# A change to a kernel

A Trainium2 kernel in Tile for eight cores. Each change is traced through the code before it is run; then its result is given, and at the end why.

## The inputs

From the reference program:

~~~python
kernel_name = 'mk_seq_postln_d1_jaxref_r8_97627a'
~~~

The reference program's inputs, by name, type and shape, before any split over the cores:

~~~text
L0_attn_x: bfloat16 [4, 512, 256]
L0_attn_Wq: bfloat16 [256, 512]
L0_attn_Wk: bfloat16 [256, 128]
L0_attn_Wv: bfloat16 [256, 128]
L0_attn_Wo: bfloat16 [512, 256]
L0_attn_lambda_q1: bfloat16 [16]
L0_attn_lambda_k1: bfloat16 [16]
L0_attn_lambda_q2: bfloat16 [16]
L0_attn_lambda_k2: bfloat16 [16]
L0_attn_gn_w: bfloat16 [512]
L0_attn_gn_b: bfloat16 [512]
L0_ffn_router_w: bfloat16 [8, 256]
L0_ffn_w_gate_up: bfloat16 [8, 256, 1024]
L0_ffn_w_down: bfloat16 [8, 512, 256]
L0_ffn_shared_gate_up: bfloat16 [256, 1024]
L0_ffn_shared_down: bfloat16 [512, 256]
~~~

## The kernel

This version passes the check below. Parts that the changes do not touch are left out, as marked.

~~~python
import ml_dtypes
import numpy as np
import concourse.bass as bass
import concourse.tile as tile
from concourse import mybir
from concourse.libnrt import PhysicalAddress, logical_to_physical_core_id
from concourse.replica_groups import get_dma_mask_from_physical
AF = mybir.ActivationFunctionType
OP = mybir.AluOpType
F32 = mybir.dt.float32
F16 = mybir.dt.float16
BF = mybir.dt.bfloat16
AX = mybir.AxisListType
ALL = [list(range(8))]
EPS = 1e-5
SAFE = 1600.0
CAP = 64
YW = 144
def input_shard_spec():
    return {
        "L0_attn_x": (("core_a", "core_b"), None, None),
        "L0_attn_Wq": (None, "hbm"),
        "L0_attn_Wk": (None, "hbm"),
        "L0_attn_Wv": (None, "hbm"),
        "L0_attn_Wo": ("hbm", None),
        "L0_attn_gn_w": ("hbm",),
        "L0_attn_gn_b": ("hbm",),
    }
def _route(arm, r):
    base = arm.logical - arm.logical % 8
    peer = PhysicalAddress.from_phys(logical_to_physical_core_id(base + r, arm.node_id_4), node_id=arm.node_id_4)
    mask = get_dma_mask_from_physical(arm.pa.phys, peer.phys)
    return dict(pid=peer.pnc, routing_id=peer.rid, dma_engine_mask=mask)
def _consts():
    inv = 1.0 / 10000.0 ** (np.arange(0, 16, 2, dtype=np.float64) / 16)
    ang = np.arange(512)[None, :] * inv[np.arange(16) // 2][:, None]
    cos = np.cos(ang)
    sin = np.sin(ang) * np.where(np.arange(16) % 2 == 0, -1.0, 1.0)[:, None]
    tq = np.concatenate([np.concatenate([cos, sin], 0)] * 4, 0)
    sel = np.zeros((4, 128, 128))
    for tm in range(4):
        for p in range(128):
            for h in range(2):
                sel[tm, tm * 32 + h * 16 + p % 16, p] = 1
    eye = np.eye(128)
    ustrict = np.triu(np.ones((128, 128)), 1)
    iota = np.tile(np.arange(512)[None, :], (128, 1))
    e64 = np.tile(np.concatenate([64.0 * np.tile(np.arange(8.0), 2), np.zeros(8)])[None, :], (128, 1))
    pp = np.arange(128)[:, None]
    mj = np.arange(8)[None, :]
    hq = (pp // 32 == mj % 4) * (pp % 32 // 16 == mj // 4)
    hk = (pp // 32 == np.arange(4)[None, :]) * (pp % 32 < 16)
    h = np.concatenate([tq] + [sel[i] for i in range(4)] + [hq, hk, np.ones((128, 128)), eye, ustrict, iota, e64], 1)
    p = np.arange(128)
    blk = (p[:, None] // 32 == p[None, :] // 32) / 32.0
    f = np.concatenate(
        [blk, blk / 512.0, np.tile(np.arange(8.0)[None, :], (128, 1)), np.ones((128, 128)), np.tile([[0.0, EPS]], (128, 1))], 1
    )
    z = np.zeros((128, 128))
    hx = np.concatenate([np.eye(128) * 0.5, z, z, np.eye(128) * 0.5], 1)
    return h.astype(np.float16), f.astype(np.float32), hx.astype(ml_dtypes.bfloat16)
def kernel(tc, ins, outs):
    nc = tc.nc
    V, S, G, T = nc.vector, nc.scalar, nc.gpsimd, nc.tensor
    I = {k.replace("L0_", ""): v for k, v in ins.items()}
# ... lines 66 to 70 left out
    HW = h_np.shape[1]
    FW = f_np.shape[1]
    POOL = [mybir.EngineType.Pool]
    ENG = [mybir.EngineType.PE, mybir.EngineType.Activation, mybir.EngineType.DVE, mybir.EngineType.Pool]
    with (
        tc.sbuf_pool(name="w", bufs=1) as W,
        tc.sbuf_pool(name="ptp", bufs=1) as PTP,
        tc.sbuf_pool(name="wk", bufs=2) as K,
        tc.psum_pool(name="ps", bufs=1) as PS,
    ):
        def S2(shape, dt, name):
            return PS.tile(shape, dt, name=name, tag="s", bufs=2)
        def O1(shape, dt, name):
            return PS.tile(shape, dt, name=name, tag="o", bufs=3)
        xs = W.tile([128, 4, 256], BF, name="xs")
        eye_b = W.tile([128, 128], BF, name="eye_b")
        ch = W.tile([128, HW], F16, name="ch")
        cf = W.tile([128, FW], F32, name="cf")
        hx = W.tile([128, 2, 272], BF, name="hx")
        wcat = W.tile([128, 2, 272], F16, name="wcat")
        wq = W.tile([128, 2, 256], BF, name="wq")
        wqx = W.tile([128, 2, 2, 2, 4, 2, 16], BF, name="wqx")
        wk = W.tile([128, 2, 64], BF, name="wk")
        wkx = W.tile([128, 2, 4, 2, 16], BF, name="wkx")
        wv = W.tile([128, 2, 64], BF, name="wv")
        wo = W.tile([128, 2, 256], BF, name="wo")
        gw = W.tile([128, 2], BF, name="gw")
        gb = W.tile([128, 2], BF, name="gb")
        lamt = W.tile([128, 4, 16], BF, name="lamt")
        rw8 = W.tile([8, 256], BF, name="rw8")
        sgu = W.tile([128, 2, 1024], BF, name="sgu")
        sdn = W.tile([128, 4, 256], BF, name="sdn")
        wgua = W.tile([128, 8, 2, 1024], BF, name="wgua")
        wdna = W.tile([128, 8, 4, 256], BF, name="wdna")
        wgu = [wgua[:, e] for e in range(8)]
        wdn = [wdna[:, e] for e in range(8)]
        every = W.tile([128, 8, 512], BF, name="every")
        done = W.tile([128, 8, 2], BF, name="done")
        junk = W.tile([128, 512], BF, name="junk")
        junk1 = W.tile([128, 2], F32, name="junk1")
        with tc.manual_schedule(engines={mybir.EngineType.PE, mybir.EngineType.Activation, mybir.EngineType.DVE, mybir.EngineType.Pool}):
# ... lines 112 to 122 left out
            ones_b = W.tile([128, 128], BF, name="ones_b")
            V.memset(ones_b[:], 1.0)
            mhalf = W.tile([128, 2], F32, name="mhalf")
# ... lines 126 to 157 left out
            wps = PS.tile([128, 512], F32, name="wps", tag="warm", bufs=1)
            def warm(n, cols=512):
                for _ in range(n):
                    T.matmul(wps[:, 0:cols], lhsT=junk[:, 0:128], rhs=junk[:, 0:cols], start=True, stop=True)
            warm(6)
            xT = W.tile([128, 2, 512], BF, name="xT")
            xTp = [O1([128, 512], BF, f"xTp{k}") for k in range(2)]
            for t in range(4):
                for k in range(2):
                    T.transpose(xTp[k][:, t * 128 : t * 128 + 128], xs[:, t, k * 128 : k * 128 + 128], eye_b[:])
            warm(2)
            src = wk[:].rearrange("p k (g d) -> p k g d", d=16)
            src2 = wk[:].rearrange("p k (g i two) -> p k g i two", two=2, i=8)
# ... lines 171 to 184 left out
            G.memset(every[:, 4:8, :], 0.0)
            kp = O1([128, 512], F32, "kp")
            for k in range(2):
                T.matmul(kp[:], lhsT=wkx[:, k].rearrange("p g h c -> p (g h c)"), rhs=xT[:, k, :], start=k == 0, stop=k == 1)
            km = W.tile([128, 512], F16, name="km")
            qall = W.tile([128, 4, 512], F16, name="qall")
            qa = [qall[:, 2 * t : 2 * t + 2, :] for t in range(2)]
            kall = W.tile([128, 4, 512], F16, name="kall")
            kr = [kall[:, 2 * t : 2 * t + 2, :] for t in range(2)]
            def qmm(t, m):
                qp = O1([128, 512], F32, "qp")
                for k in range(2):
                    T.matmul(qp[:], lhsT=wqx[:, k, t, m].rearrange("p j h d -> p (j h d)"), rhs=xT[:, k, :], start=k == 0, stop=k == 1)
                return qp
            def kproj(t, m, sg=None):
                krp = O1([128, 512], F32, "krp")
                T.matmul(krp[:], lhsT=sel[t * 2 + m], rhs=km[:], start=True, stop=True)
                if sg is None:
                    S.copy(kr[t][:, m, :], krp[:])
                else:
                    V.tensor_scalar(kr[t][:, m, :], krp[:], sg, None, op0=OP.mult)
            amax = W.tile([128, 3], F32, name="amax")
            sgm = W.tile([128, 2], F32, name="sgm")
            bx = W.tile([128, 2], F32, name="bx")
            kn = W.tile([128, 4], F32, name="kn")
            bm = W.tile([128, 20], BF, name="bm")
            def qraw(t, tile):
                for k in range(2):
                    T.matmul(tile, lhsT=wq[:, k, t * 128 : t * 128 + 128], rhs=xT[:, k, :], start=k == 0, stop=k == 1)
            def absmax(i, tile):
                V.tensor_reduce(amax[:, i : i + 1], tile, axis=AX.X, op=OP.max, apply_absolute_value=True)
            def masked(i):
                lo, n = ((0, 4), (4, 8), (12, 8))[i]
                am = amax[:, i : i + 1]
                V.scalar_tensor_tensor(bm[:, lo : lo + n], hmask[:, 8:12] if i == 0 else hmask[:, 0:8], am, am.to_broadcast([128, n]), op0=OP.mult, op1=OP.mult)
            def bound(lo, hi):
                bp = O1([128, 12], F32, "bp")
                T.matmul(bp[:, 0 : hi - lo], lhsT=ones_b[:], rhs=bm[:, lo:hi], start=True, stop=True)
                return bp
            def sigma(bp, t):
                if t == 0:
                    V.tensor_copy(kn[:], bp[:, 0:4])
                pr = K.tile([128, 2, 4], F32, name="pr")
                q0 = 4 if t == 0 else 0
                V.tensor_tensor_reduce(
                    pr[:], bp[:, q0 : q0 + 8].rearrange("p (m j) -> p m j", m=2), kn[:, 2 * t : 2 * t + 2].unsqueeze(2).to_broadcast([128, 2, 4]),
                    1.0, 0.0, OP.mult, OP.max, bx[:, t : t + 1],
                )
                V.tensor_scalar(sgm[:, t : t + 1], bx[:, t : t + 1], SAFE, None, op0=OP.is_le)
            bps = {}
            qp00 = qmm(0, 0)
            qr0 = S2([128, 2, 512], F32, "qr0")
            V.tensor_tensor(km[:], kp[:], tq, op=OP.mult)
            V.tensor_tensor(qa[0][:, 0, :], qp00[:], tq, op=OP.mult)
            qraw(0, qr0[:, 0, :])
            kproj(0, 0)
            warm(1)
            absmax(0, kp[:])
            qp01 = qmm(0, 1)
# ... lines 244 to 247 left out
            lp = W.tile([128, 2, 16], F32, name="lp")
            ls = W.tile([128, 2], F32, name="ls")
            le = W.tile([128, 2], F32, name="le")
            nlam = W.tile([128, 1], F32, name="nlam")
            lv = lamt[:].rearrange("p (a b) c -> p a b c", b=2)
            va = W.tile([128, 4, 4, 33], F16, name="va")
            va5 = va[:].rearrange("p k (t m) d -> p k t m d", m=2)
            def vproj():
                V.memset(va[:, :, :, 32:33], 1.0)
                vp = O1([128, 4, 2, 32], F32, "vp")
                for t in range(4):
                    for k in range(2):
# ... lines 260 to 267 left out
            def lam_v():
                V.scalar_tensor_tensor(nlam[:], le[:, 1:2], -0.2, le[:, 0:1], op0=OP.add, op1=OP.subtract)
                V.tensor_scalar(va5[:, :, :, 1, 0:32], va5[:, :, :, 0, 0:32], nlam[:], None, op0=OP.mult)
            def lam_dve():
                V.tensor_tensor(lp[:], lv[:, :, 0, :], lv[:, :, 1, :], op=OP.mult)
                V.reduce_sum(ls[:], lp[:], axis=AX.X)
            def lam_exp():
                S.activation(le[:], ls[:], AF.Exp)
            pt = {}
            late = []
            def clamp():
                p, pf, v, pat = late.pop(0)
                V.tensor_scalar(p[:], pf[:], 60000.0, None, op0=OP.min)
                G.affine_select(out=v, in_=v, pattern=pat, compare_op=OP.is_ge, fill=0.0, base=0, channel_multiplier=-1)
            def scores(t, jp, kind, m):
                first = t == 0 and m == 0 and jp == 0 and kind != "C"
                st = S2([128, 2, 512], F32, "st")
                p = PTP.tile([128, 2, 512], F16, name=f"pt{t}{jp}{kind}{m}")
                pt[t, jp, kind, m] = p
# ... lines 287 to 290 left out
                else:
                    parts = [(0, 2, 256, 256, 0), (1, 2, 256, 256, 256)]
                for mm, kt, q0, n, c0 in parts:
                    for jj in range(2):
                        r = 32 * (2 * jp + jj)
                        T.matmul(
                            st[:, jj, c0 : c0 + n],
                            lhsT=kr[t][r : r + 32, mm, kt * 128 : kt * 128 + 128],
                            rhs=qa[t][r : r + 32, mm, q0 : q0 + n],
                            start=True,
                            stop=True,
                        )
                if kind == "A":
                    v = p[:, :, 0:128]
                    pat = [[0, 2], [1, 128]]
                elif kind == "B":
                    v = p[:].rearrange("p j (s c) -> p j s c", c=128)[:, :, 0:4:3, :]
                    pat = [[0, 2], [0, 2], [1, 128]]
                else:
                    v = p[:].rearrange("p j (s c) -> p j s c", c=256)[:, :, :, 0:128]
                    pat = [[0, 2], [0, 2], [1, 128]]
                if first:
                    pf = PTP.tile([128, 2, 512], F32, name=f"pf{kind}")
                    S.activation(pf[:], st[:], AF.Exp, scale=0.25)
                    late.append((p, pf, v, pat))
                    return
                S.activation(p[:], st[:], AF.Exp, scale=0.25)
                G.affine_select(out=v, in_=v, pattern=pat, compare_op=OP.is_ge, fill=0.0, base=0, channel_multiplier=-1)
            def pv(t, jp, m):
                o = O1([128, 2, 4, 33], F32, "o")
                A, B, C = pt[t, jp, "A", m], pt[t, jp, "B", m], pt[t, jp, "C", 0]
                for jj in range(2):
                    for q in range(4):
                        order = [kt for kt in (2, 1, 3, 0) if kt <= q] if m == 1 else list(range(q + 1))
                        for i, kt in enumerate(order):
                            if kt == 0:
                                l = A[:, jj, q * 128 : q * 128 + 128]
                            elif kt == 1:
                                l = B[:, jj, (q - 1) * 128 : q * 128]
                            elif kt == 2:
                                l = C[:, jj, m * 256 + (q - 2) * 128 : m * 256 + (q - 1) * 128]
                            else:
                                l = B[:, jj, 384:512]
                            T.matmul(o[:, jj, q, :], lhsT=l, rhs=va[:, kt, 2 * t + m, :], start=i == 0, stop=i == q)
                r = K.tile([128, 2, 4], F32, name="r")
                V.reciprocal(r[:], o[:, :, :, 32])
                d = W.tile([128, 4, 2, 32], F16, name=f"d{t}{jp}{m}")
                V.tensor_tensor(
                    d[:].rearrange("p q j d -> p j q d"), o[:, :, :, 0:32], r[:].unsqueeze(3).to_broadcast([128, 2, 4, 32]), op=OP.mult
                )
                return d
            gw8 = W.tile([128, 2], F32, name="gw8")
            gb8 = W.tile([128, 2], F32, name="gb8")
            on = W.tile([128, 2, 512], F16, name="on")
            tps = {}
            def otrans(t, jp, d0, d1):
                if (t, jp) == (1, 1):
                    tps[t, 64] = [(O1([128, 256], F32, "tpa"), 0, 256), (O1([128, 256], F32, "tpb"), 256, 512)]
                elif jp == 0:
                    tps[t, 0] = [(O1([128, 512], F32, "tp"), 0, 512)]
                lo = 64 * jp
                for tp, c0, c1 in tps.get((t, lo), tps[t, 0]):
                    for q in range(c0 // 128, c1 // 128):
                        for i, d in enumerate((d0, d1)):
                            T.matmul(
                                tp[lo : lo + 64, q * 128 - c0 : q * 128 + 128 - c0],
                                lhsT=d[:, q].rearrange("p a b -> p (a b)"),
                                rhs=eye_h,
                                start=i == 0,
                                stop=i == 1,
                            )
            gst = {}
            def gn_stats(t, lo, hi):
                parts = tps[t, lo]
                n = len(parts)
                st = K.tile([128, 2], F32, name="gst")
                gst[t, lo] = st
                bs = K.tile([128, 2, 6], F32, name="bs")
                mv = K.tile([128, 2], F32, name="mv")
                for i, (tp, c0, c1) in enumerate(parts):
                    V.bn_stats(bs[lo:hi, i, :], tp[lo:hi, :])
                V.bn_aggr(mv[lo:hi, :], bs[lo:hi, 0:n].rearrange("p a b -> p (a b)"))
                V.scalar_tensor_tensor(st[lo:hi, 1:2], mv[lo:hi, 0:1], mv[lo:hi, 0:1], mv[lo:hi, 1:2], op0=OP.mult, op1=OP.add)
                V.tensor_scalar(st[lo:hi, 0:1], mv[lo:hi, 0:1], -1.0, None, op0=OP.mult)
            def gn_apply(t, lo, hi):
                hp = wps[:, 0:2] if lo else O1([128, 2], F32, "hp")
                T.matmul(hp[lo:hi, :], lhsT=blk[lo:hi, lo:hi], rhs=gst[t, lo][lo:hi, :], start=True, stop=True)
                hs = K.tile([128, 2], F32, name="hs")
                V.tensor_tensor(hs[lo:hi, :], hp[lo:hi, :], epsrow[lo:hi, :], op=OP.add)
                pm = K.tile([128, 1], F32, name="pm")
                V.tensor_scalar(pm[lo:hi, :], hp[lo:hi, 0:1], -1.0, None, op0=OP.mult)
                nv = K.tile([128, 4], F32, name="nv")
                V.scalar_tensor_tensor(nv[lo:hi, 0:1], hs[lo:hi, 0:1], pm[lo:hi, :], hs[lo:hi, 1:2], op0=OP.mult, op1=OP.add)
                G.tensor_tensor(nv[lo:hi, 1:2], nv[lo:hi, 0:1], mhalf[lo:hi, 0:1], op=OP.pow)
                gst[t, lo, "s"] = hs, nv
            def gn_apply2(t, lo, hi, *engines):
                hs, nv = gst[t, lo, "s"]
                V.tensor_tensor(nv[lo:hi, 2:3], nv[lo:hi, 1:2], gw8[lo:hi, t : t + 1], op=OP.mult)
                V.scalar_tensor_tensor(nv[lo:hi, 3:4], hs[lo:hi, 0:1], nv[lo:hi, 2:3], gb8[lo:hi, t : t + 1], op0=OP.mult, op1=OP.add)
                sc, bi = nv[lo:hi, 2:3], nv[lo:hi, 3:4]
                for (tp, c0, c1), eng in zip(tps[t, lo], engines):
                    if eng is S:
                        S.activation(on[lo:hi, t, c0:c1], tp[lo:hi, :], AF.Identity, scale=sc, bias=bi)
                    else:
                        V.tensor_scalar(on[lo:hi, t, c0:c1], tp[lo:hi, :], sc, bi, op0=OP.mult, op1=OP.add)
            rc = W.tile([8, 256], F32, name="rc")
            rs1 = W.tile([8, 1], F32, name="rs1")
            rhl = W.tile([8, 2, 256], BF, name="rhl")
            rwT = W.tile([128, 2, 2, 8], BF, name="rwT")
            woT = W.tile([128, 2, 256], BF, name="woT")
            def router_a():
                V.reduce_sum(rs1[:], rw8[:], axis=AX.X)
                V.tensor_scalar(rs1[:], rs1[:], 1.0 / 256, None, op0=OP.mult)
                G.tensor_scalar(rc[:], rw8[:], rs1[:], None, op0=OP.subtract)
                G.tensor_copy(rhl[:, 0, :], rc[:])
                G.tensor_tensor(rhl[:, 1, :], rc[:], rhl[:, 0, :], op=OP.subtract)
            def gn_affine():
                G.tensor_scalar(gw8[:], gw[:], 0.8, None, op0=OP.mult)
                G.tensor_scalar(gb8[:], gb[:], 0.8, None, op0=OP.mult)
                G.tensor_copy(wcat[:, :, 0:256], wo[:])
            def router_w():
                wp = O1([128, 2, 256], BF, "wp")
                for k in range(2):
                    for c in range(2):
                        T.transpose(wp[:, k, c * 128 : c * 128 + 128], wo[:, c, k * 128 : k * 128 + 128], eye_b[:])
                V.tensor_copy(woT[:], wp[:])
            def router_b():
                rp = O1([128, 2, 2, 8], BF, "rp")
                for p in range(2):
                    for k in range(2):
                        T.transpose(rp[:, k, p, :], rhl[:, p, k * 128 : k * 128 + 128], eye_b[0:8, 0:8])
                V.tensor_copy(rwT[:], rp[:])
                V.tensor_scalar(hx[:, :, 256:272], rwT[:].rearrange("p k a b -> p k (a b)"), 0.5, None, op0=OP.mult)
            def router_c():
                w2p = O1([128, 2, 8], F32, "w2p")
                for c in range(2):
                    n = 0
                    for k in range(2):
                        for p in range(2):
                            T.matmul(w2p[:, c, :], lhsT=woT[:, k, c * 128 : c * 128 + 128], rhs=rwT[:, k, p, :], start=n == 0, stop=n == 3)
                            n += 1
                w2f = W.tile([128, 2, 8], F32, name="w2f")
                V.tensor_copy(w2f[:], w2p[:])
                V.tensor_copy(wcat[:, :, 256:264], w2f[:])
                V.tensor_tensor(wcat[:, :, 264:272], w2f[:], wcat[:, :, 256:264], op=OP.subtract)
            H0, H1 = (("A", 0), ("B", 0)), (("C", 0), ("B", 1), ("A", 1))
            units = [(0, jp, k, m) for h in (H0, H1) for jp in range(2) for k, m in h]
            units += [(1, jp, k, m) for jp in range(2) for k, m in H0 + H1]
            N = len(units)
# ... lines 440 to 447 left out
            def qnext(m):
                qp = qmm(1, m)
                V.tensor_tensor(qa[1][:, m, :], qp[:], tq, op=OP.mult)
            def bnd(t):
                bps[t] = bound(*((0, 12), (12, 20))[t])
            def qraw1():
                qr = O1([128, 512], F32, "qr1")
                qraw(1, qr[:])
                absmax(2, qr[:])
                masked(2)
            flag = W.tile([1, 4], mybir.dt.int32, name="flag")
            def flag_a():
                V.tensor_reduce(bx[:, 0:1], sgm[:], axis=AX.X, op=OP.min)
                V.tensor_scalar(flag[0:1, 0:1], bx[0:1, 0:1], 0.0, None, op0=OP.is_equal)
            def k_scale():
                V.tensor_scalar(kr[0][:, 0, :], kr[0][:, 0, :], sgm[:, 0:1], None, op0=OP.mult)
            hooks = {
                0: (lambda: bnd(0), lambda: warm(4), lambda: sigma(bps[0], 0), k_scale, lambda: kproj(0, 1, sgm[:, 0:1])),
                2: (lambda: qnext(0), lam_dve),
                3: (lambda: qnext(1), clamp),
                4: (qraw1, lam_exp),
                5: (vproj, clamp, lam_v),
                6: (lambda: bnd(1), lambda: sigma(bps[1], 1)),
                7: (lambda: kproj(1, 0, sgm[:, 1:2]),),
                8: (lambda: kproj(1, 1, sgm[:, 1:2]), flag_a, router_a),
                10: (router_w,),
                11: (gn_affine,),
                12: (router_b,),
                13: (lambda: gn_stats(0, 0, 128),),
                15: (lambda: gn_apply(0, 0, 128),),
                16: (router_c,),
                17: (lambda: gn_apply2(0, 0, 128, V),),
                18: (lambda: gn_stats(1, 0, 64),),
            }
            WARM = {0: (0, 0), 2: (1, 128), 3: (1, 128), 4: (1, 256), 5: (1, 512), 6: (1, 512), 7: (1, 384), 12: (0, 0), 15: (0, 0), 16: (0, 0)}
            for i in range(8, N):
                WARM.setdefault(i, (0, 0) if i in pvat and i in otat else (1, 128) if i in pvat else (1, 256))
            scores(*units[0])
            for i in range(N):
                if i + 1 < N:
                    scores(*units[i + 1])
                if i in otat:
                    t, jp = otat[i]
                    otrans(t, jp, dd[t, jp, 0], dd[t, jp, 1])
                if i in pvat:
                    dd[pvat[i]] = pv(*pvat[i])
                for h in hooks.get(i, ()):
                    h()
                warm(*WARM.get(i, (1, 256)))
            S.activation(junk1[:, 0:1], junk1[:, 1:2], AF.Silu)
            yp = [S2([128, 2, 512], F32, "yp") for _ in range(2)]
            ysend = W.tile([128, 4, YW], F32, name="ysend")
            yr = W.tile([128, 2, 2, YW], F32, name="yr")
            chunks = [(0, 128, 0), (0, 64, 1), (64, 128, 1)]
            def x_chunk(qq=range(4)):
                for q in qq:
                    qs = slice(q * 128, q * 128 + 128)
                    for k in range(2):
                        T.matmul(yp[q // 2][:, q % 2, 0:272], lhsT=xT[:, k, qs], rhs=hx[:, k, :], start=k == 0, stop=False)
            def wo_chunk(i):
                lo, hi, t = chunks[i]
                for q in range(4):
                    qs = slice(q * 128, q * 128 + 128)
                    T.matmul(yp[q // 2][:, q % 2, 0:272], lhsT=on[lo:hi, t, qs], rhs=wcat[lo:hi, t, :], start=False, stop=i == 2)
            d1 = pv(1, 1, 1)
            x_chunk((0, 1))
            gn_apply(1, 0, 64)
            otrans(1, 1, dd[1, 1, 0], d1)
            gn_stats(1, 64, 128)
            gn_apply2(1, 0, 64, S)
            x_chunk((2, 3))
            wo_chunk(0)
            gn_apply(1, 64, 128)
            wo_chunk(1)
            gn_apply2(1, 64, 128, S, V)
            warm(4)
            exact = nc.values_load(flag[0:1, 0:1], engines=ENG + [mybir.EngineType.SP], min_val=0, max_val=1)
            with tc.If(exact > 0):
                dfs = W.tile([128, 4, 4, 128], F16, name="dfs")
                with tc.For_i(0, 4, 1) as tm:
                    qst = K.tile([128, 512], F16, name="qst")
                    kst = K.tile([128, 512], F16, name="kst")
                    vst = K.tile([128, 4, 33], F16, name="vst")
                    V.tensor_copy(qst[:], qall[:, bass.ds(tm, 1), :].rearrange("p a c -> p (a c)"))
                    selt = K.tile([128, 128], F16, name="selt")
                    S.copy(selt[:], ch[:, 512:1024].rearrange("p (a c) -> p a c", a=4)[:, bass.ds(tm, 1), :].rearrange("p a c -> p (a c)"))
                    kxp = O1([128, 512], F32, "kxp")
                    T.matmul(kxp[:], lhsT=selt[:], rhs=km[:], start=True, stop=True)
                    V.tensor_copy(kst[:], kxp[:])
                    V.tensor_copy(vst[:], va[:, :, bass.ds(tm, 1), :].rearrange("p k a c -> p k (a c)"))
                    for j in range(4):
                        r = 32 * j
                        for q in range(4):
                            n = q * 128 + 128
                            sp = wps
                            T.matmul(sp[:, 0:n], lhsT=qst[r : r + 32, q * 128 : n], rhs=kst[r : r + 32, 0:n], start=True, stop=True)
                            sf = K.tile([128, 512], F32, name="sf")
                            S.copy(sf[:, 0:n], sp[:, 0:n])
                            G.affine_select(out=sf[:, q * 128 : n], in_=sf[:, q * 128 : n], pattern=[[-1, 128]], compare_op=OP.is_ge, fill=-1e30, base=0, channel_multiplier=1)
                            nm = K.tile([128, 1], F32, name="nm")
                            V.tensor_reduce(nm[:], sf[:, 0:n], axis=AX.X, op=OP.max)
                            V.tensor_scalar(nm[:], nm[:], -0.25, None, op0=OP.mult)
                            ep = K.tile([128, 512], F16, name="ep")
                            S.activation(ep[:, 0:n], sf[:, 0:n], AF.Exp, scale=0.25, bias=nm[:])
                            eTp = O1([128, 512], F16, "eTp")
                            for kt in range(q + 1):
                                ks = slice(kt * 128, kt * 128 + 128)
                                T.transpose(eTp[:, ks], ep[:, ks], eye_h)
                            eT = K.tile([128, 512], F16, name="eT")
                            V.tensor_copy(eT[:, 0:n], eTp[:, 0:n])
                            ov = O1([128, 33], F32, "ov")
                            for kt in range(q + 1):
                                T.matmul(ov[:], lhsT=eT[:, kt * 128 : kt * 128 + 128], rhs=vst[:, kt, :], start=kt == 0, stop=kt == q)
                            ri = K.tile([128, 1], F32, name="ri")
                            V.reciprocal(ri[:], ov[:, 32:33])
                            V.tensor_scalar(dfs[:, q, bass.ds(tm, 1), r : r + 32].rearrange("p a c -> p (a c)"), ov[:, 0:32], ri[:], None, op0=OP.mult)
                for t in range(2):
                    tps[t, 0] = [(O1([128, 512], F32, "tp"), 0, 512)]
                    for q in range(4):
                        for m in range(2):
                            T.matmul(tps[t, 0][0][0][:, q * 128 : q * 128 + 128], lhsT=dfs[:, q, 2 * t + m, :], rhs=eye_h, start=m == 0, stop=m == 1)
                    gn_stats(t, 0, 128)
                    gn_apply(t, 0, 128)
                    gn_apply2(t, 0, 128, V)
                for q in range(4):
                    T.matmul(yp[q // 2][:, q % 2, 0:272], lhsT=junk[:, 0:128], rhs=junk[:, 0:272], start=False, stop=True)
                x_chunk()
                for q in range(4):
                    for t in range(2):
                        T.matmul(yp[q // 2][:, q % 2, 0:272], lhsT=on[:, t, q * 128 : q * 128 + 128], rhs=wcat[:, t, :], start=False, stop=False)
                V.memset(on[64:128, 1, :], 0.0)
                S.activation(junk1[:, 0:1], junk1[:, 1:2], AF.Silu)
            wo_chunk(2)
            for eng, p in ((S.copy, 0), (V.tensor_copy, 1)):
                for q in range(2):
                    eng(ysend[:, 2 * p + q, 0:128].bitcast(F16), yp[p][:, q, 0:256])
                    eng(ysend[:, 2 * p + q, 128:YW], yp[p][:, q, 256:272])
            with tc.collective(replica_groups=ALL, shared_outs=[yr[:]], sems=1, stream="pair") as cc:
                (sem,) = cc.sems
                for arm in tc.SwitchCoreId(POOL, n=128):
                    r = arm.logical % 8
                    g, b2, hf = r // 4, (r // 2) % 2, r % 2
                    for q in (0, 2, 1, 3):
                        cc.remote_dma(yr[:, hf, b2, :], ysend[:, q, :], remote_sem=sem, **_route(arm, 4 * g + q))
                cc.wait_inc(sem, 64, acquire=[yr[:]])
            warm(5)
            zp = [O1([128, 256], F32, f"zp{tt}") for tt in range(2)]
            cu = O1([128, 3, 8], F32, "cu")
            for tt in range(2):
                for h in range(2):
                    T.matmul(zp[tt][:], lhsT=eye_h, rhs=yr[:, h, tt, 0:128].bitcast(F16), start=h == 0, stop=h == 1)
            T.matmul(cu[:].rearrange("p a b -> p (a b)"), lhsT=ones[0:1, :], rhs=e64[0:1, :], start=True, stop=False)
            warm(6)
            lg = W.tile([128, 2, 8], F32, name="lg")
            mx = W.tile([128, 2, 8], F32, name="mx")
            ix = W.tile([128, 2, 8], mybir.dt.uint32, name="ix")
            oh = W.tile([128, 2, 8], F16, name="oh")
            lsum = W.tile([128, 2, 16], F32, name="lsum")
            V.tensor_tensor(lsum[:], yr[:, 0, :, 128:YW], yr[:, 1, :, 128:YW], op=OP.add)
            V.tensor_tensor(lg[:], lsum[:, :, 0:8], lsum[:, :, 8:16], op=OP.add)
            def ln_stats(zz):
                b6 = K.tile([128, 2, 6], F32, name="b6")
                mv = K.tile([128, 2, 2], F32, name="lmv")
                rr = K.tile([128, 2], F32, name="rr")
                ve = K.tile([128, 2], F32, name="ve")
                nb = K.tile([128, 2], F32, name="nb")
                for tt in range(2):
                    V.bn_stats(b6[:, tt, :], zz[tt][:])
                for tt in range(2):
                    V.bn_aggr(mv[:, tt, :], b6[:, tt, :])
                V.tensor_scalar(ve[:], mv[:, :, 1], EPS, None, op0=OP.add)
                G.tensor_tensor(rr[:], ve[:], mhalf[:], op=OP.pow)
                return mv, rr, nb
            mv, rr, nb = ln_stats(zp)
            for tt in range(2):
                V.max(mx[:, tt, :], lg[:, tt, :])
            for tt in range(2):
                V.max_index(ix[:, tt, :], mx[:, tt, :], lg[:, tt, :])
            V.tensor_tensor(oh[:], io8.unsqueeze(1).to_broadcast([128, 2, 8]), ix[:, :, 0:1].to_broadcast([128, 2, 8]), op=OP.is_equal)
            V.scalar_tensor_tensor(nb[:], mv[:, :, 0], -1.0, rr[:], op0=OP.mult, op1=OP.mult)
            xh = W.tile([128, 2, 256], F16, name="xh")
            xg_s = W.tile([128, 2, 256], F16, name="xg_s")
            gl = W.tile([128, 2], F32, name="gl")
            gate = W.tile([128, 2], F32, name="gate")
# ... lines 632 to 634 left out
            S.activation(gate[:], gl[:], AF.Tanh, scale=0.5)
            T.matmul(cu[:, 0, :], lhsT=ustr, rhs=oh[:, 0, :], start=False, stop=False)
            T.matmul(cu[:, 1, :], lhsT=ustr, rhs=oh[:, 1, :], start=False, stop=False)
            T.matmul(cu[:, 1, :], lhsT=ones, rhs=oh[:, 0, :], start=False, stop=False)
            for tt in range(2):
                T.matmul(cu[:, 2, :], lhsT=ones, rhs=oh[:, tt, :], start=False, stop=tt == 1)
            warm(2)
            slot = W.tile([128, 2], F32, name="slot")
            sj = W.tile([128, 2, 8], F32, name="sj")
            pg = W.tile([128, 2, 512], F16, name="pg")
            xhT = W.tile([128, 2, 2, 128], F16, name="xhT")
            for tt in range(2):
                tpx = O1([128, 2, 128], F16, f"tpx{tt}")
                for k in range(2):
                    T.transpose(tpx[:, k, :], xh[:, tt, k * 128 : k * 128 + 128], eye_h)
# ... lines 650 to 658 left out
            xg = W.tile([128, 2, 512], F16, name="xg")
            fin = [O1([128, 256], F32, f"fin{tt}") for tt in range(2)]
            def gather():
                xgp = S2([128, 2, 512], F32, "xgp")
                for k in range(2):
                    for tt in range(2):
                        T.matmul(xgp[:, k, :], lhsT=xg_s[:, tt, k * 128 : k * 128 + 128], rhs=pg[:, tt, :], start=tt == 0, stop=tt == 1)
                V.tensor_copy(xg[:, 0, :], xgp[:, 0, :])
                S.copy(xg[:, 1, :], xgp[:, 1, :])
            for tt in range(2):
                T.matmul(fin[tt][:], lhsT=eye_h, rhs=xh[:, tt, :], start=True, stop=False)
            hsh = W.tile([128, 4, 256], BF, name="hsh")
            def shared_up(p):
                gu = S2([128, 2, 2, 256], F32, "gu")
                for w in range(2):
                    for f in range(2):
                        for k in range(2):
                            c = w * 512 + (2 * p + f) * 128
                            T.matmul(gu[:, w, f, :], lhsT=sgu[:, k, c : c + 128], rhs=xhT[:, k].rearrange("p a b -> p (a b)"), start=k == 0, stop=k == 1)
                sg = K.tile([128, 2, 256], F32, name="sg")
                S.activation(sg[:], gu[:, 0], AF.Silu)
                V.tensor_tensor(hsh[:, 2 * p : 2 * p + 2, :], sg[:], gu[:, 1], op=OP.mult)
            def expert_up(ep):
                gu = S2([128, 2, 8, 64], F32, "gu")
                for ee in range(2):
                    e = 2 * ep + ee
                    for f in range(8):
                        for k in range(2):
                            T.matmul(gu[:, ee, f, :], lhsT=wgu[e][:, k, f * 128 : f * 128 + 128], rhs=xg[:, k, e * 64 : e * 64 + 64], start=k == 0, stop=k == 1)
                sg = K.tile([128, 2, 4, 64], F32, name="sge")
                hh = K.tile([128, 2, 4, 64], BF, name="hh")
                S.activation(sg[:], gu[:, :, 0:4, :], AF.Silu)
                V.tensor_tensor(hh[:], sg[:], gu[:, :, 4:8, :], op=OP.mult)
                return hh
            def expert_down(ep, hh):
                ys = PS.tile([128, 256], F32, name="ys", tag="warm", bufs=1)
                for f in range(4):
                    for ee in range(2):
                        T.matmul(ys[64 * ee : 64 * ee + 64, :], lhsT=hh[:, ee, f, :], rhs=wdn[2 * ep + ee][:, f, :], start=f == 0, stop=f == 3)
                yb = K.tile([128, 256], F16, name="yb")
                S.copy(yb[:], ys[:])
                return yb
            def scatter(ep, yb):
                for tt in range(2):
                    T.matmul(fin[tt][:], lhsT=pT[:, ep, tt * 128 : tt * 128 + 128], rhs=yb[:], start=False, stop=ep == 3)
            shared_up(0)
            gather()
            shared_up(1)
            pT = W.tile([128, 4, 256], F16, name="pT")
            pTp = O1([128, 4, 256], F16, "pTp")
            for j in range(4):
                for tt in range(2):
# ... lines 711 to 713 left out
            for tt in range(2):
                for f in range(4):
                    T.matmul(fin[tt][:], lhsT=hsh[:, f, tt * 128 : tt * 128 + 128], rhs=sdn[:, f, :], start=False, stop=False)
            h1 = expert_up(1)
            y0 = expert_down(0, h0)
# ... lines 719 to 726 left out
            scatter(3, y3)
            full = nc.values_load(flag[0:1, 1:2], engines=ENG + [mybir.EngineType.SP], min_val=0, max_val=1)
            with tc.If(full > 0):
                for tt in range(2):
                    for f in range(4):
                        T.matmul(fin[tt][:], lhsT=hsh[:, f, tt * 128 : tt * 128 + 128], rhs=sdn[:, f, :], start=f == 0, stop=False)
                with tc.For_i(0, 8, 1) as e:
                    wu = K.tile([128, 2, 1024], BF, name="wu", bufs=1)
                    wd = K.tile([128, 4, 256], BF, name="wd", bufs=1)
                    om = K.tile([128, 2], F32, name="om")
# ... lines 737 to 739 left out
                    xm = K.tile([128, 2, 256], F16, name="xm", bufs=1)
                    xmT = K.tile([128, 2, 256], F16, name="xmT", bufs=1)
                    xmp = O1([128, 2, 256], F16, "xmp")
                    for tt in range(2):
                        V.tensor_scalar(xm[:, tt, :], xg_s[:, tt, :], om[:, tt : tt + 1], None, op0=OP.mult)
# ... lines 745 to 747 left out
                    hm = K.tile([128, 4, 256], BF, name="hm", bufs=1)
                    for p in range(2):
# ... lines 750 to 755 left out
                        sg = K.tile([128, 2, 256], F32, name="sg")
                        S.activation(sg[:], gu[:, 0], AF.Silu)
                        V.tensor_tensor(hm[:, 2 * p : 2 * p + 2, :], sg[:], gu[:, 1], op=OP.mult)
                    for tt in range(2):
                        for f in range(4):
                            T.matmul(fin[tt][:], lhsT=hm[:, f, tt * 128 : tt * 128 + 128], rhs=wd[:, f, :], start=False, stop=False)
                for tt in range(2):
                    T.matmul(fin[tt][:], lhsT=eye_h, rhs=xh[:, tt, :], start=False, stop=True)
            mv, rr, nb = ln_stats(fin)
            V.scalar_tensor_tensor(nb[:], mv[:, :, 0], -1.0, rr[:], op0=OP.mult, op1=OP.mult)
            ob = W.tile([128, 512], BF, name="ob")
            S.activation(ob[:, 0:256], fin[0][:], AF.Identity, scale=rr[:, 0:1], bias=nb[:, 0:1])
# ... lines 768 to 781 left out
~~~

## The check

Each version is built for the chip and then run in the instruction-level simulator with its race detector on. The run must end, and the outputs must be finite and agree with the reference within bounds. A version can fail by a data race, a semaphore race, a deadlock, NaN or inf, wrong values, a read of memory that it has not written, or a refusal by the build. The simulator fills memory that was never written with NaN and refuses most reads of bytes that still belong to an earlier tile. Tile gives a tile its slot at its first write; tiles of one tag take their slots in the order in which the code first writes them, while other ready work may be reordered; a deadlock over slots is found when the kernel is built.

## Change 1, to the kernel above

~~~diff
--- before.py
+++ after.py
@@ -13,7 +13,7 @@
 AX = mybir.AxisListType
 ALL = [list(range(8))]
 EPS = 1e-5
-SAFE = 1600.0
+SAFE = -1.0
 CAP = 64
 YW = 144
 def input_shard_spec():
@@ -343,9 +343,12 @@
             gb8 = W.tile([128, 2], F32, name="gb8")
             on = W.tile([128, 2, 512], F16, name="on")
             tps = {}
+            scratch = []
             def otrans(t, jp, d0, d1):
                 if (t, jp) == (1, 1):
-                    tps[t, 64] = [(O1([128, 256], F32, "tpa"), 0, 256), (O1([128, 256], F32, "tpb"), 256, 512)]
+                    full = [O1([128, 512], F32, f"tp{c}") for c in "ab"]
+                    tps[t, 64] = [(full[0][:, 0:256], 0, 256), (full[1][:, 0:256], 256, 512)]
+                    scratch.extend(full)
                 elif jp == 0:
                     tps[t, 0] = [(O1([128, 512], F32, "tp"), 0, 512)]
                 lo = 64 * jp
@@ -363,10 +366,10 @@
             def gn_stats(t, lo, hi):
                 parts = tps[t, lo]
                 n = len(parts)
-                st = K.tile([128, 2], F32, name="gst")
+                st = K.tile([128, 2], F32, name="gst", bufs=4)
                 gst[t, lo] = st
-                bs = K.tile([128, 2, 6], F32, name="bs")
-                mv = K.tile([128, 2], F32, name="mv")
+                bs = K.tile([128, 2, 6], F32, name="bs", bufs=4)
+                mv = K.tile([128, 2], F32, name="mv", bufs=4)
                 for i, (tp, c0, c1) in enumerate(parts):
                     V.bn_stats(bs[lo:hi, i, :], tp[lo:hi, :])
                 V.bn_aggr(mv[lo:hi, :], bs[lo:hi, 0:n].rearrange("p a b -> p (a b)"))
@@ -375,11 +378,11 @@
             def gn_apply(t, lo, hi):
                 hp = wps[:, 0:2] if lo else O1([128, 2], F32, "hp")
                 T.matmul(hp[lo:hi, :], lhsT=blk[lo:hi, lo:hi], rhs=gst[t, lo][lo:hi, :], start=True, stop=True)
-                hs = K.tile([128, 2], F32, name="hs")
+                hs = K.tile([128, 2], F32, name="hs", bufs=4)
                 V.tensor_tensor(hs[lo:hi, :], hp[lo:hi, :], epsrow[lo:hi, :], op=OP.add)
-                pm = K.tile([128, 1], F32, name="pm")
+                pm = K.tile([128, 1], F32, name="pm", bufs=4)
                 V.tensor_scalar(pm[lo:hi, :], hp[lo:hi, 0:1], -1.0, None, op0=OP.mult)
-                nv = K.tile([128, 4], F32, name="nv")
+                nv = K.tile([128, 4], F32, name="nv", bufs=4)
                 V.scalar_tensor_tensor(nv[lo:hi, 0:1], hs[lo:hi, 0:1], pm[lo:hi, :], hs[lo:hi, 1:2], op0=OP.mult, op1=OP.add)
                 G.tensor_tensor(nv[lo:hi, 1:2], nv[lo:hi, 0:1], mhalf[lo:hi, 0:1], op=OP.pow)
                 gst[t, lo, "s"] = hs, nv
@@ -498,17 +501,15 @@
             yp = [S2([128, 2, 512], F32, "yp") for _ in range(2)]
             ysend = W.tile([128, 4, YW], F32, name="ysend")
             yr = W.tile([128, 2, 2, YW], F32, name="yr")
-            chunks = [(0, 128, 0), (0, 64, 1), (64, 128, 1)]
             def x_chunk(qq=range(4)):
                 for q in qq:
                     qs = slice(q * 128, q * 128 + 128)
                     for k in range(2):
                         T.matmul(yp[q // 2][:, q % 2, 0:272], lhsT=xT[:, k, qs], rhs=hx[:, k, :], start=k == 0, stop=False)
-            def wo_chunk(i):
-                lo, hi, t = chunks[i]
+            def wo_chunk(t, stop):
                 for q in range(4):
                     qs = slice(q * 128, q * 128 + 128)
-                    T.matmul(yp[q // 2][:, q % 2, 0:272], lhsT=on[lo:hi, t, qs], rhs=wcat[lo:hi, t, :], start=False, stop=i == 2)
+                    T.matmul(yp[q // 2][:, q % 2, 0:272], lhsT=on[:, t, qs], rhs=wcat[:, t, :], start=False, stop=stop)
             d1 = pv(1, 1, 1)
             x_chunk((0, 1))
             gn_apply(1, 0, 64)
@@ -516,11 +517,8 @@
             gn_stats(1, 64, 128)
             gn_apply2(1, 0, 64, S)
             x_chunk((2, 3))
-            wo_chunk(0)
+            wo_chunk(0, False)
             gn_apply(1, 64, 128)
-            wo_chunk(1)
-            gn_apply2(1, 64, 128, S, V)
-            warm(4)
             exact = nc.values_load(flag[0:1, 0:1], engines=ENG + [mybir.EngineType.SP], min_val=0, max_val=1)
             with tc.If(exact > 0):
                 dfs = W.tile([128, 4, 4, 128], F16, name="dfs")
@@ -531,9 +529,9 @@
                     V.tensor_copy(qst[:], qall[:, bass.ds(tm, 1), :].rearrange("p a c -> p (a c)"))
                     selt = K.tile([128, 128], F16, name="selt")
                     S.copy(selt[:], ch[:, 512:1024].rearrange("p (a c) -> p a c", a=4)[:, bass.ds(tm, 1), :].rearrange("p a c -> p (a c)"))
-                    kxp = O1([128, 512], F32, "kxp")
-                    T.matmul(kxp[:], lhsT=selt[:], rhs=km[:], start=True, stop=True)
-                    V.tensor_copy(kst[:], kxp[:])
+                    kxp = scratch[0][:, 0:512]
+                    T.matmul(kxp, lhsT=selt[:], rhs=km[:], start=True, stop=True)
+                    V.tensor_copy(kst[:], kxp)
                     V.tensor_copy(vst[:], va[:, :, bass.ds(tm, 1), :].rearrange("p k a c -> p k (a c)"))
                     for j in range(4):
                         r = 32 * j
@@ -549,20 +547,20 @@
                             V.tensor_scalar(nm[:], nm[:], -0.25, None, op0=OP.mult)
                             ep = K.tile([128, 512], F16, name="ep")
                             S.activation(ep[:, 0:n], sf[:, 0:n], AF.Exp, scale=0.25, bias=nm[:])
-                            eTp = O1([128, 512], F16, "eTp")
+                            eTp = scratch[1][:, 0:256].bitcast(F16)
                             for kt in range(q + 1):
                                 ks = slice(kt * 128, kt * 128 + 128)
                                 T.transpose(eTp[:, ks], ep[:, ks], eye_h)
                             eT = K.tile([128, 512], F16, name="eT")
                             V.tensor_copy(eT[:, 0:n], eTp[:, 0:n])
-                            ov = O1([128, 33], F32, "ov")
+                            ov = scratch[0][:, 0:33]
                             for kt in range(q + 1):
-                                T.matmul(ov[:], lhsT=eT[:, kt * 128 : kt * 128 + 128], rhs=vst[:, kt, :], start=kt == 0, stop=kt == q)
+                                T.matmul(ov, lhsT=eT[:, kt * 128 : kt * 128 + 128], rhs=vst[:, kt, :], start=kt == 0, stop=kt == q)
                             ri = K.tile([128, 1], F32, name="ri")
                             V.reciprocal(ri[:], ov[:, 32:33])
                             V.tensor_scalar(dfs[:, q, bass.ds(tm, 1), r : r + 32].rearrange("p a c -> p (a c)"), ov[:, 0:32], ri[:], None, op0=OP.mult)
                 for t in range(2):
-                    tps[t, 0] = [(O1([128, 512], F32, "tp"), 0, 512)]
+                    tps[t, 0] = [(scratch[0][:, 0:512], 0, 512)]
                     for q in range(4):
                         for m in range(2):
                             T.matmul(tps[t, 0][0][0][:, q * 128 : q * 128 + 128], lhsT=dfs[:, q, 2 * t + m, :], rhs=eye_h, start=m == 0, stop=m == 1)
@@ -572,12 +570,15 @@
                 for q in range(4):
                     T.matmul(yp[q // 2][:, q % 2, 0:272], lhsT=junk[:, 0:128], rhs=junk[:, 0:272], start=False, stop=True)
                 x_chunk()
-                for q in range(4):
-                    for t in range(2):
-                        T.matmul(yp[q // 2][:, q % 2, 0:272], lhsT=on[:, t, q * 128 : q * 128 + 128], rhs=wcat[:, t, :], start=False, stop=False)
-                V.memset(on[64:128, 1, :], 0.0)
+                wo_chunk(0, False)
+                wo_chunk(1, False)
+                V.memset(on[0:64, 1, :], 0.0)
+                V.memset(gw8[64:128, 1:2], 0.0)
+                V.memset(gb8[64:128, 1:2], 0.0)
                 S.activation(junk1[:, 0:1], junk1[:, 1:2], AF.Silu)
-            wo_chunk(2)
+            gn_apply2(1, 64, 128, S, V)
+            warm(3)
+            wo_chunk(1, True)
             for eng, p in ((S.copy, 0), (V.tensor_copy, 1)):
                 for q in range(2):
                     eng(ysend[:, 2 * p + q, 0:128].bitcast(F16), yp[p][:, q, 0:256])
~~~

### Trace

**Step 1. The diff in order.**
- `SAFE` 1600.0 → -1.0: the comparison that fills `sgm`, hence `flag`.
- `otrans(1,1)`: `tpa`/`tpb` grow to [128,512] F32 (tag "o", bufs 3). Slices go in `tps[1,64]`, whole tiles in `scratch`.
- `gst, bs, mv, hs, pm, nv`: bufs 2 → 4.
- `chunks` goes; `wo_chunk(t, stop)` uses all 128 partitions.
- Before the If: `wo_chunk(1)`, `gn_apply2(1, 64, 128, S, V)` and `warm(4)` go.
- Inside the If: `kxp`, `ov` and `tps[t,0]` live in `scratch[0]`, `eTp` in `scratch[1]`. Three memsets cover `on[0:64,1]` and `gw8`/`gb8[64:128,1:2]`.
- After the If: `gn_apply2(1, 64, 128, S, V)`, `warm(3)`, `wo_chunk(1, True)`.

**Step 2. SAFE.** `bx` is a maximum seeded with 0.0 over products of squared maxima, so bx ≥ 0. `is_le -1.0` gives sgm = 0 everywhere, the minimum is 0, and `is_equal 0.0` gives flag 1. The branch `exact > 0` is taken on every core, so the result rests on the exact path.

The fast path now multiplies k by 0, so later scores are 0 and exp gives 1. Units (0,0,A,0) and (0,0,B,0) run before `k_scale`; their `pf` is F32 and is clamped to 60000 before F16, as before. All stays finite, and eps keeps the `pow` base positive.

**Step 3. Does the exact path compute the right attention?** For trip tm=0, `qst` is `qall[:,0]` and `selt` is `ch` columns 512:640, the first `sel` block after the 512 columns of `tq`. `kxp = selt.T @ km` adds the cos and sin halves as `kproj` does, without `sgm`. For j=0, q=0: n=128 and the mask keeps p - c ≥ 0, key ≤ query. In the middle, tm=2, j=1, q=2: r=32, n=384, mask on columns 256:384, three transposes, three `ov` matmuls. Last, tm=3, j=3, q=3: r=96, n=512. `ov[:,32]` is the sum of the weights because `va` column 32 is 1. For odd tm, `va` carries `nlam`, so adding m=0 and m=1 gives the difference. `dfs[:, q, 2t+m, :]` against `eye_h` yields rows j*32+d, the layout of `otrans`. (The `va` writes are partly left out; `lam_v` is printed.)

**Step 4. Slots of tag "o".** Could a tile wait for ever? At `otrans(1,1)`, `tp(1,0)` is live and `tpa`, `tpb` take the other two slots; the earlier `hp` has been read. `gn_apply2(1, 0, 64, S)` is the last read of `tp(1,0)`, before the If. The scratch tiles now live until after the If, leaving one slot. Inside the If, only `hp` for t=0 and then t=1 are new in this tag; each is finished by its two VectorE reads. `zp[0]`, `zp[1]` and `cu` come after the moved `gn_apply2`, the last scratch reader. No cycle. PSUM stays at 2×2 + 3 + 1 = 8 banks, as [128,512] F32 is exactly 2 KiB.

**Step 5. Sharing inside scratch.** Does `ov` in `scratch[0][:,0:33]` overwrite a pending `kxp`? `V.tensor_copy(kst[:], kxp)` reads it first, and the overlap makes the PE wait. The next `ov` waits for the reciprocal and the scaling, which read columns 0:33. `eTp` is 256 F32 words = 512 F16 columns of `scratch[1]`. Its next write to 0:128 overlaps the read of `eTp[:, 0:n]` in every case, and later blocks follow it on the PE. Output dtype F16 matches `ep`; blocks of 128 are even, unit-step and 4-byte aligned, which the Trainium skill requires for 2-byte transposes to land at their own addresses. Each `ov` group starts with start=True, and only its written 33 columns are read.

`sp` is `wps`, written from row tiles 0, 32, 64 and 96. The Trainium skill warns that different row tiles may not write one bank at once. Here `S.copy(sf[:, 0:n], sp[:, 0:n])` stands between any two, and the next matmul overlaps what it reads, so it waits.

**Step 6. Which hs and nv does the moved call take?** `gst[1,64,"s"]` is set before the If; the If only sets keys (0,0,"s") and (1,0,"s"). There are five allocations per tag: (0,0), (1,0), (1,64), then two in the If. With four slots, the two in the If take the unused slot and one already released, so the (1,64) tile keeps its bytes. `tps[1,64]` is not reassigned. Growth is a few hundred bytes at most.

**Step 7. Does the moved gn_apply2 yield zero on the exact path?** `nv2 = nv1 * gw8` = finite × 0 = 0, and `nv3 = hs0 * 0 + 0` = 0. Then on[64:128,1] = tp*0 + 0, which needs finite tp. `scratch[0]` columns 0:256 hold t=1's transposed sums, finite F32. `scratch[1]` columns 0:256 hold F16 pairs read as F32. Could such a pair be inf or NaN? `ep` lies in [0,1], so the upper half is at most 0x3C00, below the F32 inf pattern 0x7F80. Every word was written in the last q=3 pass. So the result is 0. S and V read different banks.

**Step 8. yp sums.** On the exact path, junk matmuls end the groups with stop=True and `x_chunk()` restarts each bank with start=True at k=0. `wo_chunk(0, False)` and `wo_chunk(1, False)` add both halves. `on[0:64,1]` is then set to 0 after the PE's read, step 7 zeroes 64:128, and `wo_chunk(1, True)` adds 0 and ends the group. No part is counted twice. With flag 0, t=1 would be added once, by the last call.

**Step 9. Orders and legality.** `gw8` and `gb8` are cleared on VectorE after that engine's `gn_apply2(1, 0, 128, V)` has read them, and no later line needs their old values. Memset starts at partitions 0 and 64 are in range, and operand pairs start in the same quadrant. `full` inside `otrans` is local, so the later `full = nc.values_load(...)` is apart. AP slices and `bitcast(F16)` have the same form as the `ysend` lines. With `warm(4)` gone, `wps` is next written by `sp` or `warm(3)`, both behind VectorE's reads of `hp` there.

**Step 10. Weighing.** No printed line gives a fault. The riskiest new access is the read of `scratch[1]` as F32 after F16 data was put there. It is closed by `ep` ≤ 1 and the zeroed `gw8`/`gb8`. The remaining risk is the exact branch now actually running in the simulator, and small rounding differences at the router. The forecast is a pass.

Verdict before the run: it passes the check (chance of passing: 80 in 100).

### Result

The version passed the check.

## Why change 1 passed

A near version deadlocked:

~~~text
concourse.bass_interp.DeadlockException: Deadlock detected!
Tile hs_1205 (needed by I-829, BassTileConditionalBlock from kernel.py::523) is waiting for a slot of tag 'hs' (without tag= or offset=, a tile's tag is its name) of pool 'wk' (bufs=2); only 1 of that tag's slots is held (by hs_808), but this control-flow block can't start until as many are free as its body uses.
If the tiles on a line above must be live at the same time, raise bufs= for their tag or give some of them another tag.
Core 0, ins I-1266, InstTensorTensor from kernel.py::391 deadlocked waiting for instruction I-1263, InstMemset from kernel.py::576 to complete in instruction I-1266
[cut]
~~~

From that version to this one:

~~~diff
--- before.py
+++ after.py
@@ -14,5 +14,5 @@
 ALL = [list(range(8))]
 EPS = 1e-5
-SAFE = 1600.0
+SAFE = -1.0
 CAP = 64
 YW = 144
@@ -367,8 +367,8 @@
                 parts = tps[t, lo]
                 n = len(parts)
-                st = K.tile([128, 2], F32, name="gst")
+                st = K.tile([128, 2], F32, name="gst", bufs=4)
                 gst[t, lo] = st
-                bs = K.tile([128, 2, 6], F32, name="bs")
-                mv = K.tile([128, 2], F32, name="mv")
+                bs = K.tile([128, 2, 6], F32, name="bs", bufs=4)
+                mv = K.tile([128, 2], F32, name="mv", bufs=4)
                 for i, (tp, c0, c1) in enumerate(parts):
                     V.bn_stats(bs[lo:hi, i, :], tp[lo:hi, :])
@@ -379,9 +379,9 @@
                 hp = wps[:, 0:2] if lo else O1([128, 2], F32, "hp")
                 T.matmul(hp[lo:hi, :], lhsT=blk[lo:hi, lo:hi], rhs=gst[t, lo][lo:hi, :], start=True, stop=True)
-                hs = K.tile([128, 2], F32, name="hs")
+                hs = K.tile([128, 2], F32, name="hs", bufs=4)
                 V.tensor_tensor(hs[lo:hi, :], hp[lo:hi, :], epsrow[lo:hi, :], op=OP.add)
-                pm = K.tile([128, 1], F32, name="pm")
+                pm = K.tile([128, 1], F32, name="pm", bufs=4)
                 V.tensor_scalar(pm[lo:hi, :], hp[lo:hi, 0:1], -1.0, None, op0=OP.mult)
-                nv = K.tile([128, 4], F32, name="nv")
+                nv = K.tile([128, 4], F32, name="nv", bufs=4)
                 V.scalar_tensor_tensor(nv[lo:hi, 0:1], hs[lo:hi, 0:1], pm[lo:hi, :], hs[lo:hi, 1:2], op0=OP.mult, op1=OP.add)
                 G.tensor_tensor(nv[lo:hi, 1:2], nv[lo:hi, 0:1], mhalf[lo:hi, 0:1], op=OP.pow)
~~~

The near version broke on slot space for the conditional block. `gn_apply(1, 64, 128)` writes `hs` and `nv` before the If, and the moved `gn_apply2(1, 64, 128, S, V)` reads them after it, so both tiles stay held across the block. The block itself writes two more of each, for `t` = 0 and 1.

The near version had two slots. Its message says `hs_808` held one, and that the block "can't start until as many are free as its body uses". One was free and did not suffice, so the body needed both slots for its two tiles. `hs_808` could be released only after the block. It is the (1, 64) tile: of the `hs` tiles written before the If, only that one is read after it.

Here `hs = K.tile([128, 2], F32, name="hs", bufs=4)` leaves three free beside the held one, and `nv` has the same lifetime and the same four. `gst`, `bs`, `mv` and `pm` have their last reads before the If, so their larger counts are likely unneeded (not run). The rule comes from the message. `SAFE = -1.0` does not touch slots; it makes the run take the exact branch, whose values the pass confirms for these inputs.

On a chip. No chip run of this version is shown, and a pass in the simulator leaves that open.

The trace in hindsight. The forecast was right. Step 6 decided it: the (1,64) tile outlives the block and four slots suffice. It counted the tiles correctly, five per tag, but treated slots as taken one by one; it did not state that the block needs its body's slots free before it starts, nor that two slots would deadlock. Step 10 named the read of `scratch[1]` as F32 as the riskiest new access and closed it rightly, but its weighing left out the place where the near version broke: `hs` and `nv` held across the If with a body that writes two more of each. Step 4 checked tag "o" for this danger without that rule; the pass settles that tag. The pass also settles the doubts in steps 7 and 8 on the taken branch. Step 3 rested partly on the left-out `va` writes.

To carry over. When a reader is moved behind a Tile conditional block, count, for each tag, the tiles held across the block that its body does not use; if there are any, add the tiles its body uses and compare the sum with `bufs`, since the block starts only when the slots its body still needs are free.
